# A change to a kernel

A Trainium2 kernel in raw Bass. Each change is traced through the code before it is run; then its result is given, and at the end why.

## The inputs

From the reference program:

~~~python
kernel_name = 'mk_recurrent_d2_jaxref_r8_0df8f3'
~~~

The reference program's inputs, by name, type and shape:

~~~text
L0_attn_Q: float32 [4, 512, 128]
L0_attn_rot_w: float32 [3, 128]
L0_attn_scale: float32 [1]
L0_attn_bias: float32 []
L0_ffn_expert_sel: float32 [16, 128]
L0_ffn_keys: float32 [16, 128, 32]
L0_ffn_values: float32 [16, 32, 128]
L0_ffn_route_scale: float32 [1]
L1_attn_Wq: float32 [128, 128]
L1_attn_Wk: float32 [128, 128]
L1_attn_Wv: float32 [128, 128]
L1_attn_Wo: float32 [128, 128]
L1_attn_Wig: float32 [128, 4]
L1_attn_big: float32 [4]
L1_attn_Wfg: float32 [128, 4]
L1_attn_bfg: float32 [4]
L1_attn_norm_w: float32 [4, 32]
L1_attn_Wdown: float32 [128, 128]
L1_ffn_router_w: float32 [160, 128]
L1_ffn_expert_bias: float32 [160]
L1_ffn_w_gate: float32 [160, 64, 128]
L1_ffn_w_down: float32 [160, 128, 64]
L1_ffn_w_gate_shared: float32 [64, 128]
L1_ffn_w_down_shared: float32 [128, 64]
~~~

## The kernel

This version passes the check below. Parts that the changes do not touch are left out, as marked.

~~~python
import concourse.bass as bass
from concourse import mybir
from contextlib import ExitStack
F32 = mybir.dt.float32
F32R = mybir.dt.float32r
BF16 = mybir.dt.bfloat16
ALU = mybir.AluOpType
ACT = mybir.ActivationFunctionType
AX = mybir.AxisListType
P = 128
D = 128
B, S = 4, 512
TPB = S // P
NT = B * TPB
N = NT * P
LN_EPS = 1e-5
E0, H0, K0 = 16, 32, 4
EPC0 = P // H0
C0 = E0 // EPC0
R0 = C0 * 3 * EPC0
PAD0 = 8 - K0
NH, DH = 4, 32
DV = DH + 1
CAP = 15.0
NORM_EPS = 1e-6
BACKEND_EPS = 1e-6
E1, H1, K1 = 160, 64, 8
EPC1 = P // H1
C1 = E1 // EPC1
ROUTED_SCALE = 2.5
# ... lines 31 to 38 stand in the diff
    at, out = 0, {}
    for name, n in cols.items():
        out[name] = slice(at, at + n)
        at += n
    return out, at
A_AT, A_N = places(A_COLS)
B_AT, B_N = places(B_COLS)
def build(nc, x_in, a_in, b_in, w_in, x_out):
    x_rows = x_in.rearrange("(t p) d -> p t d", p=P)
    out_rows = x_out.rearrange("(t p) d -> p t d", p=P)
    comb_dram = nc.dram_tensor("combine_rows", (E1, N), F32, kind="Internal").ap()
    with ExitStack() as whole:
        def sem(name):
            return whole.enter_context(nc.semaphore(name))
        def chain(e, s):
            n = [0]
            def link(ins):
                n[0] += 1
                ins.then_inc(s, 1)
                e.wait_ge(s, n[0])
            return link
        def sb(name, shape, dt=F32, ctx=whole):
            return ctx.enter_context(nc.sbuf_tensor(name, shape, dt))
        bank = [whole.enter_context(nc.psum_tensor(f"bank{i}", [P, 512], F32)) for i in range(8)]
        A = sb("A", [P, A_N])
        Bw = sb("Bw", [P, B_N])
        a = {k: A[:, s] for k, s in A_AT.items()}
        w = {k: Bw[:, s] for k, s in B_AT.items()}
        X = sb("X", [P, NT, D])
        XT = sb("XT", [P, N])
        ident_bf = sb("ident_bf", [P, P], BF16)
        XH = sb("XH", [P, N], F32R)
        XL = sb("XL", [P, N], F32R)
        veps = sb("veps", [P, NT])
# ... lines 73 to 79 stand in the diff
                last = e.bn_stats(stats[:, t, :], X[:, t, :])
            link(last)
            for t in ts:
# ... lines 83 to 94 stand in the diff
            V = sb("V", [P, NT, D], ctx=l0)
            U = sb("U", [P, NT, D], ctx=l0)
            gate = sb("gate", [P, NT, D], ctx=l0)
            scaled = sb("scaled", [P, NT, D], ctx=l0)
            norm0 = sb("norm0", [P, NT], ctx=l0)
            comb0T = sb("comb0T", [R0, N], BF16, ctx=l0)
            sel0_bf = sb("sel0_bf", [R0, C0, P], BF16, ctx=l0)
            with ExitStack() as ph:
                rn = sb("rn", [P, 3], ctx=ph)
                rn2 = sb("rn2", [P, 3], ctx=ph)
# ... lines 105 to 108 left out
                rot = sb("rot", [P, 3, P], ctx=ph)
                Mq = sb("Mq", [P, P], ctx=ph)
                ex = sb("ex", [P, NT * E0], ctx=ph)
                prob = sb("prob", [P, NT, E0 + PAD0], ctx=ph)
                zap = sb("zap", [P, NT, E0 + PAD0], ctx=ph)
                top = sb("top", [P, NT, 8], ctx=ph)
                take = sb("take", [P, NT, 8], ctx=ph)
                tot = sb("tot", [P, NT], ctx=ph)
                cw = sb("cw", [P, NT, E0], ctx=ph)
# ... lines 118 to 124 stand in the diff
                rot_asked, rot_ready, rot_made = sem("rot_asked"), sem("rot_ready"), sem("rot_made")
                rot_product, mq_ready = sem("rot_product"), sem("mq_ready")
                logits_ready, exp_ready, parts_ready = sem("logits_ready"), sem("exp_ready"), sem("parts_ready")
                v_made, v_ready, q_made, q_ready = sem("v_made"), sem("v_ready"), sem("q_made"), sem("q_ready")
                comb_turned, comb_ready, ident_ready = sem("comb_turned"), sem("comb_ready"), sem("ident_ready")
                block = ph.enter_context(nc.Block())
                @block.sync
                def _(e):
                    for b in range(B):
                        tb = slice(TPB * b, TPB * b + TPB)
# ... lines 135 to 174 stand in the diff
                                last = e.tensor_scalar(rt[:, i, :], a["turn"], sn[:, i:i + 1], None, ALU.mult)
                            link(last)
                            for i in range(3):
# ... lines 178 to 183 stand in the diff
                    link(e.tensor_scalar(ex[:, :], ex[:, :], 1.0, None, ALU.add))
                    for i in range(PAD0):
                        e.memset(prob[:, :, E0 + i:E0 + i + 1], -1.0 - i)
                        e.memset(take[:, :, K0 + i:K0 + i + 1], -1.0 - i)
                    link(e.reciprocal(prob[:, :, 0:E0], ex[:, :].rearrange("p (t e) -> p t e", e=E0)))
                    for t in range(NT):
                        last = e.max(top[:, t, :], prob[:, t, 0:E0])
                    link(last)
                    e.tensor_reduce(tot[:, :], top[:, :, 0:K0], AX.X, ALU.add)
# ... lines 193 to 199 left out
                    link(e.tensor_scalar(tot[:, :], tot[:, :], a["route_scale"], None, ALU.mult))
# ... lines 201 to 203 left out
                    cv = cw[:, :, :].rearrange("p t (c e) -> p t c e", c=C0)
                    rv = cwr[:, :, :].rearrange("p t (c e) -> p t c e", c=C0)
# ... lines 206 to 209 left out
                    for b in range(B):
                        e.wait_ge(v_made, b + 1)
                        e.tensor_copy(V[:, TPB * b:TPB * b + TPB, :],
                                      bank[4 + b][:, :].rearrange("p (t d) -> p t d", d=D)).then_inc(v_ready, 1)
                    for i in range(2):
                        e.wait_ge(comb_turned, i + 1)
                        e.tensor_copy(comb0T[:, i * (N // 2):(i + 1) * (N // 2)],
                                      bank[i][0:R0, :].bitcast(BF16)).then_inc(comb_ready, 1)
# ... lines 218 to 237 stand in the diff
                    e.wait_ge(exp_ready, 1)
                    for b in range(B):
                        for j in range(TPB):
                            t = TPB * b + j
                            last = e.matmul(bank[4 + b][:, P * j:P * j + P], XT[:, P * t:P * t + P], rot[:, 2, :],
                                            start=True, stop=True)
                        last.then_inc(v_made, 1)
                    e.wait_ge(parts_ready, 1)
                    e.wait_ge(q_ready, 2)
                    for t in range(NT):
                        half, j = t // (NT // 2), t % (NT // 2)
                        last = e.transpose(bank[half][0:R0, :].bitcast(BF16)[:, P * j:P * j + P], parts[:, t, :],
# ... lines 250 to 252 left out
            with ExitStack() as ph:
                nmax = sb("nmax", [P, NT], ctx=ph)
                rows = sb("rows", [P, NT], ctx=ph)
                prb = sb("prb", [P, 2, S], ctx=ph)
                prT = sb("prT", [P, 2, S], ctx=ph)
                ss = sb("ss", [P, NT], ctx=ph)
                G0 = sb("G0", [P, 2, C0, S], ctx=ph)
                act0 = sb("act0", [P, 2, S], ctx=ph)
                scores_made, max_ready, probs_ready = sem("scores_made"), sem("max_ready"), sem("probs_ready")
                probs_turned, probsT_ready = sem("probs_turned"), sem("probsT_ready")
# ... lines 263 to 269 stand in the diff
                    def scores(t):
                        if t >= 2:
                            e.wait_ge(probs_ready, t - 1)
                        b = t // TPB
                        e.matmul(bank[t % 2][:, :], QT[:, P * t:P * t + P], XT[:, S * b:S * b + S],
                                 start=True, stop=True).then_inc(scores_made, 1)
                    def turn(t):
                        e.wait_ge(probs_ready, t + 1)
                        if t >= 2:
                            e.wait_ge(probsT_ready, t - 1)
                        for j in range(TPB):
                            last = e.transpose(bank[2 + t % 2][:, P * j:P * j + P], prb[:, t % 2, P * j:P * j + P],
                                               a["ident"])
                        last.then_inc(probs_turned, 1)
                    def values(t):
# ... lines 285 to 310 stand in the diff
                                 start=True, stop=True).then_inc(b_made, 1)
                    def down(g):
                        e.wait_ge(g_ready, C0 * g + C0)
                        for j in range(TPB):
                            for c in range(C0):
                                last = e.matmul(bank[4 + g][:, P * j:P * j + P], G0[:, g % 2, c, P * j:P * j + P],
                                                a["values"][:, P * c:P * c + P], start=(c == 0), stop=(c == C0 - 1))
                        last.then_inc(y_made, 1)
                    for u in range(B * C0):
# ... lines 320 to 326 stand in the diff
                    def row_max(t):
                        e.wait_ge(scores_made, t + 1)
                        link(e.tensor_reduce(nmax[:, t:t + 1], bank[t % 2][:, :], AX.X, ALU.max, negate=True))
                        e.tensor_scalar(nmax[:, t:t + 1], nmax[:, t:t + 1], a["bias"], a["bias"],
                                        ALU.subtract, ALU.add).then_inc(max_ready, 1)
                    def copy_turned(t):
                        e.wait_ge(probs_turned, t + 1)
# ... lines 334 to 344 stand in the diff
                        e.wait_ge(act_ready, u + 1)
                        if c == 0 and g >= 2:
# ... lines 347 to 418 stand in the diff
            PAIR = 2 * G
            TURNS = C1 // 2
            HALVES, GPH = 2, G // 2
            zeros = sb("zeros", [P, P], ctx=l1)
            staged = sb("staged", [P, 2, 2 * P], ctx=l1)
            gate_hi = sb("gate_hi", [P, 2, P], F32R, ctx=l1)
            gate_lo = sb("gate_lo", [P, 2, P], F32R, ctx=l1)
# ... lines 426 to 428 left out
            shared = sb("shared", [H1, G, S], ctx=l1)
            staged_in = [sem(f"staged_in{i}") for i in range(2)]
            comb_in = [[sem(f"comb_in{i}_{h}") for h in range(HALVES)] for i in range(2)]
            gate_hi_ready, gate_ready = sem("gate_hi_ready"), sem("gate_parts_ready")
            down_hi_ready, down_ready = sem("down_hi_ready"), sem("down_parts_ready")
            zeros_ready, up_made, y_made = sem("zeros_ready"), sem("up_made"), sem("y1_made")
# ... lines 435 to 442 left out
            def split(e, i, s):
# ... lines 444 to 449 left out
                e.tensor_tensor(gate_lo[:, s, :], staged[:, s, 0:P], gate_hi[:, s, :].bitcast(F32),
                                ALU.subtract).then_inc(gate_ready, 1)
                if not (isinstance(i, int) and i == 0):
                    e.wait_ge(y_made, i * PAIR + (G * s - G))
# ... lines 454 to 457 left out
            with ExitStack() as at:
# ... lines 459 to 464 left out
                logits = sb("logits", [P, NT, E1], ctx=at)
# ... lines 466 to 474 left out
                sq = sb("sq", [P, TPB, NH, DH], ctx=at)
# ... lines 476 to 509 left out
                with ExitStack() as ph:
# ... lines 511 to 519 left out
                    abs_ready, y_ready, u_ready, ln_ready = sem("abs_ready"), sem("y_ready"), sem("u1_ready"), sem("ln_ready")
                    rows_ready, rows_turned, R_made, R_ready = sem("rows_ready"), sem("rows_turned"), sem("R_made"), sem("R_ready")
                    diff_ready, scales_ready = sem("diff_ready"), sem("scales_ready")
                    dve_order, prob_ready = sem("dve_order_d"), sem("prob_ready")
                    router_exp_ready, least_ready, xh_ready = sem("router_exp_ready"), sem("least_ready"), sem("xh_ready")
                    block = ph.enter_context(nc.Block())
                    @block.tensor
                    def _(e):
# ... lines 528 to 532 left out
                        for t in range(NT):
# ... lines 534 to 539 left out
                            e.matmul(bank[t % 2][:, 0:3 * D], xt, wall, start=True, stop=True).then_inc(proj_made, 1)
                            e.matmul(bank[2 + t % 2][:, 0:E1], xt, w["router"], start=True, stop=True).then_inc(router_made, 1)
                            if t % 2 == 1:
# ... lines 543 to 545 left out
                                e.matmul(bank[4 + i % 2][:, :], w["wq" if i % 2 == 0 else "wk"],
                                         XT[:, S * (i // 2):S * (i // 2) + S], start=True, stop=True).then_inc(qk_made, 1)
# ... lines 548 to 560 left out
                    def _(e):
                        e.wait_ge(gates_made, 1)
                        e.wait_ge(bias_ready, 1)
                        e.activation(g["tf"][:, :], bank[7][:, :], ACT.Tanh, bias=bias15[:, 1:2], scale=1 / CAP).then_inc(tanh_ready, 1)
                        e.activation(g["ti"][:, :], bank[6][:, :], ACT.Tanh, bias=bias15[:, 0:1], scale=1 / CAP).then_inc(tanh_ready, 1)
                        for t in range(NT):
# ... lines 567 to 573 left out
                            e.copy(K[:, t, :], bank[t % 2][:, 2 * D:3 * D]).then_inc(proj_read_s, 1)
                            if t % 2 == 1:
# ... lines 576 to 580 left out
                                else:
                                    e.copy(dst, bank[5][:, :]).then_inc(qk_read, 1)
                        e.wait_ge(router_read, NT)
                        e.activation(prob[:, NT - TPB:NT, :], logits[:, NT - TPB:NT, :], ACT.Sigmoid).then_inc(prob_ready, 1)
                        e.wait_ge(abs_ready, 1)
                        e.activation(g["y"][:, :], g["y"][:, :], ACT.Exp, scale=-1.0).then_inc(y_ready, 1)
                        e.wait_ge(prob_ready, 1)
                        for b in range(B):
                            tb = slice(TPB * b, TPB * b + TPB)
                            e.activation(logits[:, tb, :], logits[:, tb, :], ACT.Exp, scale=-1.0).then_inc(router_exp_ready, 1)
                        e.wait_ge(u_ready, 1)
                        e.activation(g["ln"][:, :], g["u"][:, :], ACT.Ln).then_inc(ln_ready, 1)
# ... lines 593 to 595 left out
                        e.copy(R[:, :, :], bank[3][:, :].rearrange("p (j r) -> p j r", r=P)).then_inc(R_ready, 1)
# ... lines 597 to 601 left out
                    def _(e):
# ... lines 603 to 613 left out
                        def evacuate(t):
                            e.wait_ge(proj_made, t + 1)
                            e.tensor_copy(VA[:, t, :, 0:DH],
                                          bank[t % 2][:, 0:D].rearrange("p (h v) -> p h v", h=NH)).then_inc(proj_read_v, 1)
                            e.wait_ge(router_made, t + 1)
                            e.tensor_tensor(logits[:, t, :], bank[2 + t % 2][:, 0:E1], w["expert_bias"],
                                            ALU.add).then_inc(router_read, 1)
# ... lines 621 to 625 left out
                        e.tensor_scalar(g["u"][:, :], g["y"][:, :], 1.0, None, ALU.add).then_inc(u_ready, 1)
                        e.wait_ge(u_ready, 1)
# ... lines 628 to 638 left out
                        e.tensor_tensor(g["m"][:, :], g["lf"][:, :], g["M"][:, :], ALU.add).then_inc(rows_ready, 1)
                        for j in range(TPB):
                            last = e.tensor_scalar(Rdiag[:, j, :], a["ident"], g["M"][:, P * j + P - 1:P * j + P], None, ALU.mult)
# ... lines 642 to 644 left out
                        e.tensor_copy(ones_r[:, :], a["ones"])
# ... lines 646 to 649 left out
                        e.tensor_tensor(q_scale[:, :, :], R[:, 0:TPB - 1, :],
                                        bank[1][:, P:S].rearrange("p (j r) -> p j r", r=P), ALU.subtract).then_inc(diff_ready, 1)
                        e.tensor_tensor(decay[:, :, :], R[:, 0:TPB - 1, :], R[:, 1:TPB, :], ALU.subtract).then_inc(diff_ready, 1)
                    @block.gpsimd
                    def _(e):
                        for b in range(B):
                            s = slice(S * b, S * b + S)
                            e.tensor_copy(XH[:, s], XT[:, s]).then_inc(xh_ready, 1)
                            e.wait_ge(xh_ready, b + 1)
                            e.tensor_tensor(XL[:, s], XT[:, s], XH[:, s].bitcast(F32), ALU.subtract)
                        for b in range(B):
                            tb = slice(TPB * b, TPB * b + TPB)
                            e.wait_ge(router_exp_ready, b + 1)
                            e.tensor_scalar(logits[:, tb, :], logits[:, tb, :], -1.0, -1.0, ALU.mult,
                                            ALU.add).then_inc(least_ready, 1)
                with ExitStack() as ph:
# ... lines 666 to 681 left out
                    dve_order = sem("dve_order_e")
# ... lines 683 to 685 left out
                    block = ph.enter_context(nc.Block())
                    wide = NH * DV
                    @block.tensor
                    def _(e):
                        def unit(t):
# ... lines 691 to 697 left out
                            rows = slice(32 * b, 32 * b + 32)
# ... lines 699 to 735 left out
                    def _(e):
                        for t in range(NT):
                            e.wait_ge(d_made, t + 1)
                            if t >= 2:
                                e.wait_ge(c_ready, t - 1)
                            b, j = t // TPB, t % TPB
                            for h in range(NH):
                                last = e.activation(Dm[:, t % 2, h, :], bank[t % 2][:, P * h:P * h + P], ACT.Exp,
                                                    bias=aT[:, j, 32 * b + h:32 * b + h + 1])
                            last.then_inc(d_ready, 1)
                    @block.vector
                    def _(e):
# ... lines 748 to 766 left out
                        def tile(t):
# ... lines 768 to 771 left out
                            if j:
# ... lines 773 to 776 left out
                                e.tensor_tensor(O[:, t, :, :], part[:, :, :], po, ALU.add).then_inc(o_ready, 1)
# ... lines 778 to 780 left out
                            if j < TPB - 1:
# ... lines 782 to 787 left out
                                else:
# ... lines 789 to 791 left out
                                    e.tensor_tensor(St[:, j % 2, :, :], St[:, j % 2, :, :], inc[:, :, :], ALU.add).then_inc(state_ready, 1)
# ... lines 793 to 833 left out
                    def _(e):
# ... lines 835 to 841 left out
                        def keys(t):
# ... lines 843 to 848 left out
                            scale = k_scale[:, j, 32 * b:32 * b + NH].rearrange("p (h o) -> p h o", o=1).to_broadcast([P, NH, DH])
# ... lines 850 to 880 left out
                with ExitStack() as ph:
# ... lines 882 to 884 left out
                    var_ready, std_ready = sem("var_ready"), sem("head_std_ready")
                    comb_turned, comb_copied, comb_stored = sem("comb1_turned"), sem("comb1_copied"), sem("comb_stored")
                    ho_ready, ho_turned, ht_ready, s_made = sem("ho_ready"), sem("ho_turned"), sem("ht_ready"), sem("s1_made")
                    dve_order, s_read, sh_made = sem("dve_order_f"), sem("s_read"), sem("sh_made")
                    block = ph.enter_context(nc.Block())
                    @block.sync
                    def _(e):
                        for s in range(2):
                            load_chunk(e, s, slice(s, s + 1))
                        rows = comb_dram.rearrange("(k r) n -> r k n", r=TB)
                        for b in range(B):
                            e.wait_ge(comb_copied, b + 1)
                            e.dma_start(rows[:, :, S * b:S * b + S], combT[:, b, :, :]).then_inc(comb_stored, 16)
                        e.wait_ge(comb_stored, 16 * B)
                        for s in range(2):
                            for h in range(HALVES):
                                load_comb(e, s, h, EPC1 * s)
                    @block.gpsimd
                    def _(e):
                        e.memset(zeros[:, :], 0.0).then_inc(zeros_ready, 1)
                        e.wait_ge(zeros_ready, 1)
                        for s in range(2):
                            split(e, 0, s)
                    @block.scalar
                    def _(e):
                        for b in range(B):
                            e.wait_ge(comb_turned, b + 1)
                            for k in range(NB):
                                last = e.copy(combT[:, b, k, :], bank[NB * (b % 2) + k][0:TB, :])
                            last.then_inc(comb_copied, 1)
                        e.wait_ge(var_ready, 1)
                        e.activation(var[:, :, :], var[:, :, :], ACT.Sqrt).then_inc(std_ready, 1)
                        for b in range(B):
                            e.wait_ge(sh_made, b + 1)
                            e.activation(shared[:, b, :], bank[b][0:H1, :], ACT.Silu)
                            e.wait_ge(ho_turned, b + 1)
                            e.copy(HT[:, b % 2, :], bank[4 + b % 2][:, :]).then_inc(ht_ready, 1)
                    @block.vector
                    def _(e):
                        link = chain(e, dve_order)
                        link(head_divisors(e, link, B - 1))
                        link(head_divide(e, B - 1))
                        link(head_means(e, link, B - 1))
                        link(head_center(e, B - 1))
                        link(head_squares(e, B - 1))
                        head_vars(e, link, B - 1).then_inc(var_ready, 1)
                        e.wait_ge(std_ready, 1)
                        link(e.reciprocal(var[:, :, :], var[:, :, :]))
                        for b in range(B):
                            tb = slice(TPB * b, TPB * b + TPB)
                            hv = ho[:, tb, :].rearrange("p t (h d) -> p (t h) d", h=NH)
                            link(e.tensor_tensor(hv, values_of(b), spread(var, tb), ALU.mult))
                            e.tensor_tensor(ho[:, tb, :], ho[:, tb, :], og[:, tb, :], ALU.mult).then_inc(ho_ready, 1)
                        for b in range(B):
                            e.wait_ge(s_made, b + 1)
                            e.tensor_copy(S1[:, TPB * b:TPB * b + TPB, :],
                                          bank[6 + b % 2][:, :].rearrange("p (t d) -> p t d", d=D)).then_inc(s_read, 1)
                    @block.tensor
                    def _(e):
# ... lines 944 to 956 left out
                        def turn(b):
                            e.wait_ge(ho_ready, b + 1)
                            if b >= 2:
                                e.wait_ge(ht_ready, b - 1)
                            for j in range(TPB):
                                last = e.transpose(bank[4 + b % 2][:, P * j:P * j + P], ho[:, TPB * b + j, :], a["ident"])
                            last.then_inc(ho_turned, 1)
# ... lines 964 to 974 left out
            with ExitStack() as ph:
# ... lines 976 to 984 left out
                act_ready = sem("act1_ready")
# ... lines 986 to 988 left out
                block = ph.enter_context(nc.Block())
                @block.sync
                def _(e):
                    with e.Fori(1, TURNS) as i:
                        for s in range(2):
                            e.wait_ge(down_ready, i * 2 + (s - 1))
                            load_chunk(e, s, bass.ds(i * 2 + s, 1))
                            for h in range(HALVES):
                                e.wait_ge(hid_ready, i * PAIR + (G * s - PAIR + GPH * (h + 1)))
                                load_comb(e, s, h, i * (2 * EPC1) + EPC1 * s)
                    for b in range(B):
                        tb = slice(TPB * b, TPB * b + TPB)
                        e.wait_ge(x_ready, b + 1)
                        e.dma_start(out_rows[:, tb, :], X[:, tb, :]).then_inc(stored[b], 16)
                    for b in range(B):
                        e.wait_ge(stored[b], 16)
                @block.gpsimd
                def _(e):
                    with e.Fori(1, TURNS) as i:
                        for s in range(2):
                            split(e, i, s)
                @block.tensor
                def _(e):
                    def up(i, j):
                        s, g = (j // G) % 2, j % G
                        if g == 0:
                            e.wait_ge(gate_ready, i * 2 + (j // G + 1))
                        if not (isinstance(i, int) and i == 0 and j < 4):
                            e.wait_ge(act_ready, i * PAIR + (j - 3))
# ... lines 1018 to 1050 left out
                def _(e):
                    def silu(i, j):
                        e.wait_ge(up_made, i * PAIR + (j + 1))
                        if not (isinstance(i, int) and i == 0 and j < 2):
                            e.wait_ge(hid_ready, i * PAIR + (j - 1))
                        e.activation(act[:, j % 4, :], bank[j % 4][:, :], ACT.Silu).then_inc(act_ready, 1)
                    def high(i, j):
                        e.wait_ge(hid_ready, i * PAIR + (j + 1))
                        e.copy(hid_hi[:, j % RING, :], hid[:, j % RING, :]).then_inc(hi_ready, 1)
                    for j in range(LEAD):
                        silu(0, j)
                    with e.Fori(0, TURNS - 1) as i:
                        for j in range(PAIR):
                            silu(i, j + LEAD)
                            high(i, j)
                    for j in range(PAIR):
                        if j + LEAD < PAIR:
                            silu(TURNS - 1, j + LEAD)
                        high(TURNS - 1, j)
                    for b in range(B):
                        e.wait_ge(y_made, C1 * G - (B - 1) + b)
                        e.activation(yT[:, S * b:S * b + S], bank[4 + b][:, :], ACT.Silu).then_inc(yt_ready, 1)
                @block.vector
                def _(e):
# ... lines 1075 to 1101 left out
def kernel(**inputs):
# ... lines 1103 to 1107 left out
    def rows(v):
# ... lines 1109 to 1113 left out
    turn = np.zeros((P, P), f)
    for k in range(0, P, 2):
        turn[k, k + 1], turn[k + 1, k] = -1, 1
    sel0 = np.zeros((P, C0, P), f)
# ... lines 1118 to 1128 left out
    a = dict(ident=np.eye(P, dtype=f), turn=turn, ones=np.ones((P, P), f), sel0=sel0,
             expert_sel=i["L0_ffn_expert_sel"].T, keys=i["L0_ffn_keys"].transpose(1, 0, 2),
             values=i["L0_ffn_values"].reshape(C0, P, D).transpose(1, 0, 2),
             rot_c=np.repeat(i["L0_attn_rot_w"][:, 0::2], 2, axis=1).T,
             rot_s=np.repeat(i["L0_attn_rot_w"][:, 1::2], 2, axis=1).T,
             scale=rows(i["L0_attn_scale"]), bias=rows(i["L0_attn_bias"]), route_scale=rows(i["L0_ffn_route_scale"]))
# ... lines 1135 to 1165 left out
~~~

## The check

Each version is built for the chip and then run in the instruction-level simulator with its race detector on. The run must end, and the outputs must be finite and agree with the reference within bounds. A version can fail by a data race, a semaphore race, a deadlock, NaN or inf, wrong values, a read of memory that it has not written, or a refusal by the build. The simulator fills memory that was never written with NaN and refuses most reads of bytes that still belong to an earlier tile.

## Change 1, to the kernel above

~~~diff
--- before.py
+++ after.py
@@ -31,8 +31,8 @@
 TB = E1 // 2
 NB = E1 // TB
 MASKED = -30000.0
-A_COLS = dict(ident=P, turn=P, ones=P, sel0=C0 * P, expert_sel=E0, keys=C0 * P, values=C0 * D,
-              rot_c=3, rot_s=3, scale=1, bias=1, route_scale=1)
+A_COLS = dict(ident=P, turn=P, rot_c=3, rot_s=3, scale=1, bias=1, route_scale=1, expert_sel=E0,
+              ones=P, sel0=C0 * P, keys=C0 * P, values=C0 * D)
 B_COLS = dict(masked=P, wv=D, wo=D, wk=D, wq=D, wig=32, wfg=32, router=E1, wdown=D, norm_w=D,
               expert_bias=E1, big=1, bfg=1, shared_gate=H1, shared_down=D, diag=NH * DV, lane=NH)
 def places(cols):
@@ -73,7 +73,7 @@
         rstd = sb("rstd", [P, NT])
         mv = sb("mv", [P, NT, 2])
         stats = sb("stats", [P, NT, 6])
-        def norm_batch(e, link, b, Xn, std_asked, std_ready, xn_ready):
+        def norm_stats(e, link, b, std_asked):
             ts = range(TPB * b, TPB * b + TPB)
             tb = slice(TPB * b, TPB * b + TPB)
             for t in ts:
@@ -83,12 +83,15 @@
                 last = e.bn_aggr(mv[:, t, :], stats[:, t, :])
             link(last)
             e.tensor_scalar(veps[:, tb], mv[:, tb, 1], LN_EPS, None, ALU.add).then_inc(std_asked, 1)
-            e.wait_ge(std_ready, b + 1)
-            link(e.reciprocal(rstd[:, tb], rstd[:, tb]))
-            for t in ts:
+        def norm_apply(e, b, Xn, xn_ready):
+            for t in range(TPB * b, TPB * b + TPB):
                 last = e.tensor_scalar(Xn[:, t, :], X[:, t, :], mv[:, t, 0:1], rstd[:, t:t + 1],
                                        ALU.subtract, ALU.mult)
             last.then_inc(xn_ready, 1)
+        def inverse_root(e, out, v, order, n, ready):
+            e.activation(out, v, ACT.Ln).then_inc(order, 1)
+            e.wait_ge(order, n)
+            e.activation(out, out, ACT.Exp, scale=-0.5).then_inc(ready, 1)
         with ExitStack() as l0:
             Xn = sb("Xn", [P, NT, D], ctx=l0)
             QT = sb("QT", [P, N], ctx=l0)
@@ -118,7 +121,8 @@
                 cwr = sb("cwr", [P, NT, E0], ctx=ph)
                 parts = sb("parts", [P, NT, R0], BF16, ctx=ph)
                 x_loaded = [sem(f"x_loaded{b}") for b in range(B)]
-                a_loaded, b_loaded = sem("a_loaded"), sem("b_loaded")
+                a_loaded, a_rest_loaded, b_loaded = sem("a_loaded"), sem("a_rest_loaded"), sem("b_loaded")
+                early = A_AT["ones"].start
                 dve_order, act_order = sem("dve_order_a"), sem("act_order_a")
                 std_asked, std_ready, xn_ready = sem("std_asked"), sem("std_ready"), sem("xn_ready")
                 xt_turned, xt_ready = sem("xt_turned"), sem("xt_ready")
@@ -135,40 +139,48 @@
                         e.dma_start(X[:, tb, :], x_rows[:, tb, :]).then_inc(x_loaded[b], 16)
                 @block.scalar
                 def _(e):
-                    e.dma_start(A[:, :], a_in).then_inc(a_loaded, 16)
+                    e.dma_start(A[:, 0:early], a_in[:, 0:early]).then_inc(a_loaded, 16)
+                    e.dma_start(A[:, early:A_N], a_in[:, early:A_N]).then_inc(a_rest_loaded, 16)
                     e.dma_start(Bw[:, :], b_in).then_inc(b_loaded, 16)
+                    def turned(b):
+                        e.wait_ge(xt_turned, b + 1)
+                        e.copy(XT[:, S * b:S * b + S], bank[b][:, :]).then_inc(xt_ready, 1)
+                    e.wait_ge(rot_asked, 1)
+                    inverse_root(e, rn[:, :], rn2[:, :], act_order, 1, rot_ready)
                     for b in range(B):
                         tb = slice(TPB * b, TPB * b + TPB)
                         e.wait_ge(std_asked, b + 1)
-                        e.activation(rstd[:, tb], veps[:, tb], ACT.Sqrt).then_inc(std_ready, 1)
-                        if b == 0:
-                            e.wait_ge(rot_asked, 1)
-                            e.activation(rn[:, :], rn2[:, :], ACT.Sqrt).then_inc(rot_ready, 1)
-                    for b in range(B):
-                        e.wait_ge(xt_turned, b + 1)
-                        e.copy(XT[:, S * b:S * b + S], bank[b][:, :]).then_inc(xt_ready, 1)
-                    e.wait_ge(logits_ready, 1)
+                        inverse_root(e, rstd[:, tb], veps[:, tb], act_order, b + 2, std_ready)
+                        if b:
+                            turned(b - 1)
+                    turned(B - 1)
+                    e.wait_ge(logits_ready, B)
                     e.activation(ex[:, :], bank[4][:, 0:NT * E0], ACT.Exp, scale=-1.0).then_inc(exp_ready, 1)
                     for b in range(B):
                         e.wait_ge(q_made, b + 1)
                         e.copy(QT[:, S * b:S * b + S], bank[b][:, :]).then_inc(q_ready, 1)
                     e.wait_ge(b_loaded, 16)
+                @block.gpsimd
+                def _(e):
+                    e.wait_ge(a_rest_loaded, 16)
+                    e.tensor_copy(sel0_bf[:, :, :], a["sel0"][0:R0, :].rearrange("r (c m) -> r c m", c=C0))
                 @block.vector
                 def _(e):
                     link = chain(e, dve_order)
                     e.wait_ge(a_loaded, 16)
                     e.tensor_copy(ident_bf[:, :], a["ident"]).then_inc(ident_ready, 1)
-                    e.tensor_copy(sel0_bf[:, :, :], a["sel0"][0:R0, :].rearrange("r (c m) -> r c m", c=C0))
                     link(e.tensor_tensor(cs[:, :], a["rot_c"], a["rot_c"], ALU.mult))
                     link(e.tensor_tensor(sn[:, :], a["rot_s"], a["rot_s"], ALU.mult))
                     e.tensor_tensor(rn2[:, :], cs[:, :], sn[:, :], ALU.add).then_inc(rot_asked, 1)
                     for b in range(B):
                         e.wait_ge(x_loaded[b], 16)
-                        norm_batch(e, link, b, Xn, std_asked, std_ready, xn_ready)
+                        norm_stats(e, link, b, std_asked)
+                        if b:
+                            e.wait_ge(std_ready, b)
+                            norm_apply(e, b - 1, Xn, xn_ready)
                         if b == 0:
                             e.wait_ge(rot_ready, 1)
                             e.reciprocal(two[:, :], a["scale"])
-                            link(e.reciprocal(rn[:, :], rn[:, :]))
                             e.tensor_tensor(cs[:, :], a["rot_c"], rn[:, :], ALU.mult)
                             link(e.tensor_tensor(sn[:, :], a["rot_s"], rn[:, :], ALU.mult))
                             for i in range(3):
@@ -178,6 +190,8 @@
                                 last = e.scalar_tensor_tensor(rot[:, i, :], a["ident"], cs[:, i:i + 1], rt[:, i, :],
                                                               ALU.mult, ALU.subtract if i == 2 else ALU.add)
                             last.then_inc(rot_made, 1)
+                    e.wait_ge(std_ready, B)
+                    norm_apply(e, B - 1, Xn, xn_ready)
                     e.wait_ge(rot_product, 1)
                     e.tensor_scalar(Mq[:, :], bank[5][:, 0:P], two[:, 0:1], 2.0, ALU.mult, ALU.mult).then_inc(mq_ready, 1)
                     e.wait_ge(exp_ready, 1)
@@ -218,20 +232,22 @@
                 @block.tensor
                 def _(e):
                     e.wait_ge(a_loaded, 16)
+                    def logits(b):
+                        e.wait_ge(xt_ready, b + 1)
+                        for t in range(TPB * b, TPB * b + TPB):
+                            last = e.matmul(bank[4][:, E0 * t:E0 * t + E0], XT[:, P * t:P * t + P], a["expert_sel"],
+                                            start=True, stop=True)
+                        last.then_inc(logits_ready, 1)
+                    e.wait_ge(rot_made, 1)
+                    e.matmul(bank[5][:, 0:P], rot[:, 0, :], rot[:, 1, :], start=True, stop=True).then_inc(rot_product, 1)
                     for b in range(B):
                         e.wait_ge(xn_ready, b + 1)
                         for j in range(TPB):
                             last = e.transpose(bank[b][:, P * j:P * j + P], Xn[:, TPB * b + j, :], a["ident"])
                         last.then_inc(xt_turned, 1)
-                        if b == 0:
-                            e.wait_ge(rot_made, 1)
-                            e.matmul(bank[5][:, 0:P], rot[:, 0, :], rot[:, 1, :], start=True, stop=True).then_inc(rot_product, 1)
-                    for t in range(NT):
-                        if t % TPB == 0:
-                            e.wait_ge(xt_ready, t // TPB + 1)
-                        last = e.matmul(bank[4][:, E0 * t:E0 * t + E0], XT[:, P * t:P * t + P], a["expert_sel"],
-                                        start=True, stop=True)
-                    last.then_inc(logits_ready, 1)
+                        if b:
+                            logits(b - 1)
+                    logits(B - 1)
                     e.wait_ge(mq_ready, 1)
                     for b in range(B):
                         e.matmul(bank[b][:, :], Mq[:, :], XT[:, S * b:S * b + S], start=True, stop=True).then_inc(q_made, 1)
@@ -263,7 +279,15 @@
                 u_made, u_ready = sem("u_made"), sem("u_ready")
                 dve_order, act_order = sem("dve_order_b"), sem("act_order_b")
                 h_made, b_made, act_ready, g_ready = sem("h0_made"), sem("b0_made"), sem("act0_ready"), sem("g0_ready")
-                y_made, gate_ready, norm_asked = sem("y0_made"), sem("gate_ready"), sem("norm_asked")
+                y_made, gate_ready = sem("y0_made"), sem("gate_ready")
+                norm_asked, norm_ready = sem("norm_asked"), sem("norm_ready")
+                std_asked, std_ready, xn_ready = sem("std_asked1"), sem("std_ready1"), sem("xn_ready1")
+                xt_turned, xt_ready = sem("xt_turned1"), sem("xt_ready1")
+                STEPS = 4
+                def step_at(t):
+                    b, k = divmod(t - TPB - 1, STEPS)
+                    return (b, k) if 0 <= b < B else (None, None)
+                BESIDE = [(t, *step_at(t)) for t in range(NT + 1 + STEPS)]
                 block = ph.enter_context(nc.Block())
                 @block.tensor
                 def _(e):
@@ -285,26 +309,27 @@
                         e.wait_ge(probsT_ready, t + 1)
                         if t >= 2:
                             e.wait_ge(u_ready, t - 1)
+                        else:
+                            e.wait_ge(gate_ready, t + 1)
                         b = t // TPB
                         for j in range(TPB):
                             last = e.matmul(bank[4 + t % 2][:, 0:D], prT[:, t % 2, P * j:P * j + P],
                                             V[:, TPB * b + j, :], start=(j == 0), stop=(j == TPB - 1))
                         last.then_inc(u_made, 1)
-                    scores(0)
-                    for t in range(NT + 1):
-                        if t + 1 < NT:
-                            scores(t + 1)
-                        if t < NT:
-                            turn(t)
-                        if t >= 1:
-                            values(t - 1)
+                    def turn_norm(b):
+                        e.wait_ge(xn_ready, b + 1)
+                        if b >= 2:
+                            e.wait_ge(xt_ready, b - 1)
+                        else:
+                            e.wait_ge(gate_ready, b + 3)
+                        for j in range(TPB):
+                            last = e.transpose(bank[6 + b % 2][:, P * j:P * j + P], Xn[:, TPB * b + j, :], a["ident"])
+                        last.then_inc(xt_turned, 1)
                     def hidden(u):
                         g, c = u // C0, u % C0
                         if u >= 2:
                             e.wait_ge(act_ready, u - 1)
                             e.wait_ge(g_ready, u - 1)
-                        elif u == 0:
-                            e.wait_ge(u_ready, NT)
                         e.matmul(bank[u % 2][:, :], a["keys"][:, P * c:P * c + P], XT[:, S * g:S * g + S],
                                  start=True, stop=True).then_inc(h_made, 1)
                         e.matmul(bank[2 + u % 2][:, :], sel0_bf[:, c, :], comb0T[:, S * g:S * g + S],
@@ -320,7 +345,19 @@
                         hidden(u)
                         if u % C0 == 1 and u > C0:
                             down(u // C0 - 1)
+                    e.wait_ge(act_ready, B * C0)
+                    scores(0)
                     down(B - 1)
+                    for t, b, step in BESIDE:
+                        if t + 1 < NT:
+                            scores(t + 1)
+                        if t < NT:
+                            turn(t)
+                        if 1 <= t <= NT:
+                            values(t - 1)
+                        if step == STEPS - 1 and b > 0:
+                            turn_norm(b - 1)
+                    turn_norm(B - 1)
                 @block.vector
                 def _(e):
                     link = chain(e, dve_order)
@@ -334,11 +371,6 @@
                         if t >= 2:
                             e.wait_ge(u_made, t - 1)
                         e.tensor_copy(prT[:, t % 2, :], bank[2 + t % 2][:, :]).then_inc(probsT_ready, 1)
-                    row_max(0)
-                    for t in range(NT):
-                        if t + 1 < NT:
-                            row_max(t + 1)
-                        copy_turned(t)
                     for u in range(B * C0):
                         g, c = u // C0, u % C0
                         e.wait_ge(b_made, u + 1)
@@ -347,72 +379,74 @@
                             e.wait_ge(y_made, g - 1)
                         e.tensor_tensor(G0[:, g % 2, c, :], act0[:, u % 2, :], bank[2 + u % 2][:, :],
                                         ALU.mult).then_inc(g_ready, 1)
-                    sq = prb[:, 0, :].rearrange("p (t d) -> p t d", d=D)
-                    e.wait_ge(u_ready, NT)
-                    for b in range(B):
+                    def finish(b, step):
                         tb = slice(TPB * b, TPB * b + TPB)
-                        link(e.tensor_tensor(sq, U[:, tb, :], U[:, tb, :], ALU.mult))
-                        link(e.tensor_reduce(ss[:, tb], sq, AX.X, ALU.add))
-                    link(e.tensor_tensor(rows[:, :], rows[:, :], rows[:, :], ALU.mult))
-                    e.scalar_tensor_tensor(norm0[:, :], rows[:, :], 1e-8, ss[:, :], ALU.mult, ALU.max).then_inc(norm_asked, 1)
+                        if step == 0:
+                            sq = scaled[:, tb, :]
+                            e.wait_ge(u_ready, TPB * b + TPB)
+                            e.tensor_tensor(rows[:, tb], rows[:, tb], rows[:, tb], ALU.mult)
+                            link(e.tensor_tensor(sq, U[:, tb, :], U[:, tb, :], ALU.mult))
+                            link(e.tensor_reduce(ss[:, tb], sq, AX.X, ALU.add))
+                            e.scalar_tensor_tensor(norm0[:, tb], rows[:, tb], 1e-8, ss[:, tb], ALU.mult,
+                                                   ALU.max).then_inc(norm_asked, 1)
+                        elif step == 1:
+                            e.wait_ge(norm_ready, b + 1)
+                            for t in range(TPB * b, TPB * b + TPB):
+                                last = e.scalar_tensor_tensor(scaled[:, t, :], U[:, t, :], norm0[:, t:t + 1], gate[:, t, :],
+                                                              ALU.mult, ALU.mult)
+                            link(last)
+                            link(e.tensor_tensor(X[:, tb, :], X[:, tb, :], scaled[:, tb, :], ALU.add))
+                        elif step == 2:
+                            norm_stats(e, link, b, std_asked)
+                        else:
+                            e.wait_ge(std_ready, b + 1)
+                            norm_apply(e, b, Xn, xn_ready)
+                    row_max(0)
+                    for t, b, step in BESIDE:
+                        if t + 1 < NT:
+                            row_max(t + 1)
+                        if t < NT:
+                            copy_turned(t)
+                        if b is not None:
+                            finish(b, step)
                 @block.scalar
                 def _(e):
-                    for t in range(NT):
-                        e.wait_ge(max_ready, t + 1)
-                        if t >= 2:
-                            e.wait_ge(probs_turned, t - 1)
-                        e.activation(prb[:, t % 2, :], bank[t % 2][:, :], ACT.Exp, bias=nmax[:, t:t + 1],
-                                     accum_out=rows[:, t:t + 1]).then_inc(probs_ready, 1)
-                        if t >= 1:
-                            e.wait_ge(u_made, t)
-                            e.copy(U[:, t - 1, :], bank[4 + (t - 1) % 2][:, 0:D]).then_inc(u_ready, 1)
-                    e.wait_ge(u_made, NT)
-                    e.copy(U[:, NT - 1, :], bank[4 + (NT - 1) % 2][:, 0:D]).then_inc(u_ready, 1)
+                    def gate_of(g):
+                        e.wait_ge(y_made, g + 1)
+                        e.activation(gate[:, TPB * g:TPB * g + TPB, :],
+                                     bank[4 + g][:, :].rearrange("p (t d) -> p t d", d=D), ACT.Silu).then_inc(gate_ready, 1)
                     for u in range(B * C0):
                         e.wait_ge(h_made, u + 1)
                         if u >= 2:
                             e.wait_ge(g_ready, u - 1)
                         e.activation(act0[:, u % 2, :], bank[u % 2][:, :], ACT.Relu).then_inc(act_ready, 1)
-                    for b in range(B):
-                        e.wait_ge(y_made, b + 1)
-                        e.activation(gate[:, TPB * b:TPB * b + TPB, :],
-                                     bank[4 + b][:, :].rearrange("p (t d) -> p t d", d=D), ACT.Silu).then_inc(gate_ready, 1)
-            with ExitStack() as ph:
-                norm_ready = sem("norm_ready")
-                dve_order, act_order = sem("dve_order_c"), sem("act_order_c")
-                std_asked, std_ready, xn_ready = sem("std_asked1"), sem("std_ready1"), sem("xn_ready1")
-                xt_turned, xt_ready = sem("xt_turned1"), sem("xt_ready1")
-                block = ph.enter_context(nc.Block())
-                @block.scalar
-                def _(e):
-                    e.activation(norm0[:, :], norm0[:, :], ACT.Sqrt).then_inc(norm_ready, 1)
-                    for b in range(B):
-                        tb = slice(TPB * b, TPB * b + TPB)
-                        e.wait_ge(std_asked, b + 1)
-                        e.activation(rstd[:, tb], veps[:, tb], ACT.Sqrt).then_inc(std_ready, 1)
-                    for b in range(B):
+                        if u % C0 == C0 - 1 and u > C0:
+                            gate_of(u // C0 - 1)
+                    gate_of(B - 1)
+                    def turned(b):
                         e.wait_ge(xt_turned, b + 1)
-                        e.copy(XT[:, S * b:S * b + S], bank[b][:, :]).then_inc(xt_ready, 1)
-                @block.vector
-                def _(e):
-                    link = chain(e, dve_order)
-                    e.wait_ge(norm_ready, 1)
-                    link(e.reciprocal(norm0[:, :], norm0[:, :]))
-                    for b in range(B):
-                        tb = slice(TPB * b, TPB * b + TPB)
-                        for t in range(TPB * b, TPB * b + TPB):
-                            last = e.scalar_tensor_tensor(scaled[:, t, :], U[:, t, :], norm0[:, t:t + 1], gate[:, t, :],
-                                                          ALU.mult, ALU.mult)
-                        link(last)
-                        link(e.tensor_tensor(X[:, tb, :], X[:, tb, :], scaled[:, tb, :], ALU.add))
-                        norm_batch(e, link, b, Xn, std_asked, std_ready, xn_ready)
-                @block.tensor
-                def _(e):
-                    for b in range(B):
-                        e.wait_ge(xn_ready, b + 1)
-                        for j in range(TPB):
-                            last = e.transpose(bank[b][:, P * j:P * j + P], Xn[:, TPB * b + j, :], a["ident"])
-                        last.then_inc(xt_turned, 1)
+                        e.copy(XT[:, S * b:S * b + S], bank[6 + b % 2][:, :]).then_inc(xt_ready, 1)
+                    for t, b, step in BESIDE:
+                        if t < NT:
+                            e.wait_ge(max_ready, t + 1)
+                            if t >= 2:
+                                e.wait_ge(probs_turned, t - 1)
+                            e.activation(prb[:, t % 2, :], bank[t % 2][:, :], ACT.Exp, bias=nmax[:, t:t + 1],
+                                         accum_out=rows[:, t:t + 1]).then_inc(probs_ready, 1)
+                        if 1 <= t <= NT:
+                            e.wait_ge(u_made, t)
+                            e.copy(U[:, t - 1, :], bank[4 + (t - 1) % 2][:, 0:D]).then_inc(u_ready, 1)
+                        if b is not None:
+                            tb = slice(TPB * b, TPB * b + TPB)
+                            if step == 1:
+                                e.wait_ge(norm_asked, b + 1)
+                                inverse_root(e, norm0[:, tb], norm0[:, tb], act_order, 2 * b + 1, norm_ready)
+                            if step == 3:
+                                e.wait_ge(std_asked, b + 1)
+                                inverse_root(e, rstd[:, tb], veps[:, tb], act_order, 2 * b + 2, std_ready)
+                            if step == 0 and b > 0:
+                                turned(b - 1)
+                    turned(B - 1)
         with ExitStack() as l1:
             S1 = sb("S1", [P, NT, D], ctx=l1)
             G = N // S
~~~

### Trace

1. The hunks in order.
   - A_COLS: reordered; rot_c, rot_s, scale, bias, route_scale and expert_sel now precede ones, sel0, keys, values.
   - norm_batch becomes norm_stats and norm_apply; inverse_root (Ln, then Exp with scale -0.5) replaces Sqrt plus reciprocal.
   - First block semaphores: a_rest_loaded and `early` are new.
   - First block scalar/gpsimd/vector: A loaded by two DMAs; sel0_bf made on gpsimd; rstd and rn through inverse_root; XT copies interleaved; norm_apply one batch late.
   - First block tensor: rot product first, logits per batch into bank 4, logits_ready now counts 4.
   - Second block semaphores: the former third block's are moved in; STEPS, step_at, BESIDE are new.
   - Second block tensor: hidden/down run before the attention; turn_norm uses banks 6 and 7.
   - Second block vector and scalar: the same reversal, with finish and turned beside attention; the third block is removed.

2. Packing of A. `early` = 128+128+3+3+1+1+1+16 = 281. The host packing (lines 1135 to 1165) is left out, so whether it follows A_AT is not visible; nothing printed shows a mismatch. First-block printed reads of ident, turn, rot_c, rot_s, scale, expert_sel and route_scale lie below 281 and follow a_loaded. Does anything read ones, sel0, keys or values early? sel0 is read by gpsimd after `e.wait_ge(a_rest_loaded, 16)`. The printed reads of keys, values and ones come in later blocks, after gpsimd has passed that wait.

3. sel0_bf on gpsimd. The operand is SBUF to SBUF, rows 0:48, fp32 to bf16, with no PSUM operand, so the Trainium skill's ban on GPSIMD touching PSUM is not met. It carries no increment, and its first reader is hidden(u) in the next block. The earlier code handed norm0 and gate across a block end with no wait on norm_asked or gate_ready, so the block end orders completed writes. This closes.

4. First block progress. Vector: rot_asked, norm_stats(0) giving std_asked 1, then a wait for rot_ready 1. Scalar does the rot root first (act_order 1), so rot_ready arrives; then std_asked 1, act_order 2, std_ready 1. Vector b=1: std_asked 2, wait std_ready 1, norm_apply(0), xn_ready 1. Scalar b=1 supplies std_ready 2 and then waits xt_turned 1. The tensor engine has rot_made 1 and xn_ready 1 and transposes into bank 0. At b=3, scalar waits xt_turned 3; vector's norm_apply(2) needs only std_ready 3, already given. Vector's tail waits std_ready 4, given before scalar's turned(2). No cycle.

5. First block banks. logits(b) writes 16-column slices of bank 4, each with start=True and no accumulation; scalar reads after `e.wait_ge(logits_ready, B)`. Bank 5 holds the rot product, read for Mq, and mq_ready is waited before V overwrites it. Banks 0 to 3 are rewritten by Mq products after logits(3) has waited xt_ready 4. Closed.

6. inverse_root hazards. The second activation reads the first's output on the same engine, and `e.wait_ge(order, n)` stands between. The counts are 1 for rot and 2 to 5 for batches; in the second block they are 2b+1 and 2b+2, strictly rising. exp(-0.5 ln v) equals 1/sqrt(v), so dropping the reciprocals is consistent.

7. Second block, feed-forward part, 16 trips. hidden(2) waits act_ready 1 and g_ready 1. down(0) is issued after u=5, down(1) after 9, down(2) after 13. Vector at u=8 waits y_made 1 and at u=12 waits y_made 2, both already issued behind conditions that can be met. Scalar gate_of(0) at u=7 waits y_made 1; gate_of(2) at u=15 waits y_made 3. gate_of(3) needs down(3), which needs g_ready 16 and follows scores(0). scores(0) writes bank 0 after act_ready 16, so Relu(14) has read it. No cycle.

8. Bank handover. turn(0) and turn(1) take banks 2 and 3 after down(3) has waited g_ready 16. values(0) waits gate_ready 1 for bank 4, values(1) gate_ready 2 for bank 5; turn_norm(0) waits gate_ready 3 for bank 6, turn_norm(1) gate_ready 4 for bank 7. Each matches gate_of's order. Closed.

9. BESIDE by hand, with `divmod(t - TPB - 1, STEPS)`: t=4 gives b=-1, hence None. t=5,6,7,8 are b=0 steps 0..3. t=9 is (1,0), t=12 is (1,3), t=13 is (2,0), t=20 is (3,3).

10. Batch 0's finish. Vector t=5: u_ready 4 comes from scalar at t=4; norm_asked 1 follows. Scalar t=6 waits norm_asked 1 and gives norm_ready 1; vector t=6 uses it. Vector t=7 gives std_asked 1; scalar t=8 answers std_ready 1; vector t=8 writes Xn and gives xn_ready 1. Sums pass through scaled and ss with links between. No fault so far.

11. Who transposes Xn, and when does scalar want it? Scalar: `if step == 0 and b > 0: turned(b - 1)`. First trip: t=9, turned(0), whose first line is `e.wait_ge(xt_turned, b + 1)`, value 1. Tensor: `if step == STEPS - 1 and b > 0: turn_norm(b - 1)`. First trip: step 3 with b=1, which is t=12. Can the tensor queue reach t=12 while scalar sits at t=9?

12. Tensor at t=9: scores(10) waits probs_ready 9, given; turn(9) waits probs_ready 10, which scalar's Exp of t=9 gives before its stop; values(8) waits probsT_ready 9 and u_ready 7, both reachable. Tensor at t=10: scores(11) waits probs_ready 10, given. turn(10) does `e.wait_ge(probs_ready, t + 1)`, value 11. The eleventh increment is scalar's Exp for t=10, which stands after turned(0) in scalar's program. Scalar stays at probs_ready 10.

13. Could something else raise xt_turned? In this block its only increment is `last.then_inc(xt_turned, 1)` in turn_norm, on the tensor queue behind turn(10). The name is rebound to "xt_turned1", so the first block's four increments do not count. The cycle is: scalar waits xt_turned1 for turn_norm(0), which stands behind turn(10), which waits probs_ready 11 from scalar. Vector cannot break it: it stops in copy_turned(10) on probs_turned 11. Each queue holds at its wait; the Trainium skill's reorder window for TensorE only pulls weight loads ahead and keeps matmuls in program order.

14. Remaining places. XT batch 0 would be overwritten only after scores 0 to 3, and prb reuse waits probs_turned; these look sound. No operand seen is refused, and the only block-scoped growth is semaphores moved from the deleted block.

15. Weighing. Steps 2 to 10 give no earlier fault up to t=9. The cycle of steps 11 to 13 depends on program order alone and is met on every schedule, three iterations before the needed transpose. The forecast is a deadlock in the second block.

Verdict before the run: it deadlocks (chance of passing: 3 in 100).

### Result

The version deadlocked.

~~~text
DeadlockException: Deadlock detected!
simulate(): machine quiescent with 6 timeline(s) still parked — deadlock:
  Core 0: PE waits for ACT, ACT waits for PE.
  The program has branches, so an instruction said to be still to come may never run.
  Core 0: PE is stuck at I-641 (EventSemaphore, just before kernel.py:305): probs_ready (Sem131) is 10 and must be >= 11. ACT I-1150 (Activation, kernel.py:434) would add 1, but comes 2 instructions after I-1147, where ACT is stuck; 5 more instructions would add to it.
  Core 0: ACT is stuck at I-1147 (TensorCopy, kernel.py:428): xt_turned1 (Sem149) is 0 and must be >= 1. PE I-685 (Matmult, kernel.py:326) would add 1, but comes 36 instructions after I-641, where PE is stuck; 3 more instructions would add to it.
  Core 0: DVE is stuck at I-917 (EventSemaphore, just before kernel.py:373): probs_turned (Sem132) is 10 and must be >= 11. PE I-645 (Matmult, kernel.py:305) would add 1, but comes 4 instructions after I-641, where PE is stuck; 5 more instructions would add to it.
  Core 0: SP is stuck at I-1220 (EventSemaphore): barrier_Pool_Activation_PE_DVE_SP_release (Sem97) is 0 and must be >= 1. PL I-1223 (EventSemaphore, just before kernel.py:691) would add 4, but comes 1 instruction after I-1222, where PL is stuck; 4 more instructions would add to it.
  Core 0: PL is stuck at I-1222 (EventSemaphore, just before kernel.py:691): barrier_Pool_Activation_PE_DVE_SP_gather (Sem96) is 1 and must be >= 4. SP I-1596 (Drain) would add 1, but comes 1 instruction after I-1220, where SP is stuck; 18 more instructions would add to it.
~~~

## Trying a fix

Steps 11 to 13 found this cycle: PE at probs_ready 10 of 11, ACT at xt_turned1 0 of 1. turn_norm(b - 1) must precede the next Exp, so its guard moves to step 0, matching turned(b - 1); delaying turned would also do, but one line suffices.

~~~diff
--- before.py
+++ after.py
@@ -356,5 +356,5 @@
                         if 1 <= t <= NT:
                             values(t - 1)
-                        if step == STEPS - 1 and b > 0:
+                        if step == 0 and b > 0:
                             turn_norm(b - 1)
                     turn_norm(B - 1)
~~~

At t=9, 13 and 17 PE now transposes the batch that ACT copies there. xn_ready 1 to 3 come from vector at t=8, 12 and 16, whose roots ACT has already issued. turn_norm(2) needs xt_ready 1 from t=9; the tail's turn_norm(3) needs xt_ready 2 from t=13. Scores on each overwritten part of XT are finished. No count changes; a hidden race, or a value out of bounds after Ln and Exp, is the remaining risk. Chance of passing: 90 in 100.

The patched version passed the check.

The pass confirms that moving the guard in PE to step 0 clears the wait cycle at t=9, and the same cycle that would have followed at t=13; at t=17 no Exp or `turn` is left, so none stood there. It was not run on a chip. The patch cures the fault and keeps the beside-attention order. PE held `turn_norm(b - 1)` back for three more trips, and now transposes in the trip in which ACT asks for it. Printed lines show no other place to mend.

## Why change 1 failed

The rule, from the code and the message: a queue held at a wait cannot reach an increment behind it, so a signal has to be issued before its own queue waits on later work of the partner. Before the change, the copies to XT and the transposes had a block of their own after the attention, with no Exp between them. A chip would hang too; the Trainium skill's hang page lists unsatisfiable semaphore waits as a cause.

The trace in hindsight. Steps 11 to 13 decided it, and they hold. Step 14 errs in a side remark: `sem` enters every semaphore into `whole`, so none is block-scoped, and a_rest_loaded is new rather than moved; the verdict does not rest on it. The host packing order in step 2 rested on left-out lines; the failing run does not check it by values, but the patched version, which keeps the reordered A_COLS, does. That pass also supports, in the simulator, the closures of steps 3 to 10. No second fault showed.

To carry over. When work of one phase is interleaved into another engine-by-engine loop, write down for each engine the trip at which it signals and the trip at which the partner waits, and check that the signal does not stand behind a wait needing work that the partner issues only after its own wait, in the same trip or a later one.
